# Separate completion semaphores for the two parts of the input load in a gated cross-attention plus mixture-of-experts layer

A Trainium2 kernel in raw Bass, reviewed for correctness before it was run.

## The reference

~~~python
import numpy as np
import jax
import jax.numpy as jnp
def _softmax(x, axis=-1):
    return jax.nn.softmax(x, axis=axis)
def _gelu(x):
    return jax.nn.gelu(x, approximate=True)
def _silu(x):
    return jax.nn.silu(x)
def _sigmoid(x):
    return jax.nn.sigmoid(x)
def _layernorm(x, axis=-1, eps=1e-05):
    m = jnp.mean(x, axis=axis, keepdims=True)
    v = jnp.var(x, axis=axis, keepdims=True)
    return (x - m) / jnp.sqrt(v + eps)
def _scatter_add(tgt, idx, src, axis=0):
    return tgt.at[idx].add(src)
def _segment_sum(src, seg, n):
    return jax.ops.segment_sum(src, seg, n)
kernel_name = 'mk_flamingo_gated_d1_seqx_r8_226d17'
def setup_inputs(seed: int=0):
    np.random.seed(seed)
    _w = jnp.asarray
    def _rec_inputs():
        import jax
        import jax.numpy as jnp
        _rk = jax.random.key(seed)
        x = -0.0003929 + 0.9999 * jax.random.normal(jax.random.fold_in(_rk, 1), (32, 128, 128), jnp.float32)
        _lenS = 128 - jax.random.randint(jax.random.fold_in(_rk, 7), (32,), 0, max(1, 128 // 4) + 1, jnp.int32)
        _lenS2 = 77 - jax.random.randint(jax.random.fold_in(_rk, 8), (32,), 0, max(1, 77 // 4) + 1, jnp.int32)
        _ctx_1024P = jax.random.normal(jax.random.fold_in(_rk, 11), (32, 16, 128), jnp.float32)
        _ctx_1024c = jax.random.dirichlet(jax.random.fold_in(_rk, 511), 0.3 * jnp.ones((16,), jnp.float32), (32, 77))
        _ctx_1024t = jnp.einsum('bsk,bkd->bsd', _ctx_1024c, _ctx_1024P)
        _ctx_1024t = _ctx_1024t * jax.lax.rsqrt(jnp.mean(jnp.square(_ctx_1024t)) + 1e-12) * 0.953939
        ctx_1024 = 2.81802e-05 + 1.00001 * (_ctx_1024t + 0.3 * jax.random.normal(jax.random.fold_in(_rk, 611), (32, 77, 128), jnp.float32))
        _g = jax.random.normal(jax.random.fold_in(_rk, 9001), (2, 1), jnp.float32)
        _g = jnp.sign(_g) * jnp.maximum(jnp.abs(_g), 1.0) + (_g == 0) * 1.0
        g_xattn = _g[0]
        g_ffn = _g[1]
        return (x, ctx_1024, g_xattn, g_ffn)
    x, ctx_1024, g_xattn, g_ffn = _rec_inputs()
    def _L0_xattn_setup():
        import jax, jax.numpy as jnp
        import numpy as np
        B, TQ, TV, H = (8, 256, 256, 128)
        LN_EPS = 1e-05
        key = jax.random.key(seed)
        k1, k2, k3, k4 = jax.random.split(key, 4)
        query = jax.random.normal(k1, (B, TQ, H), dtype=jnp.float32)
        value = jax.random.normal(k2, (B, TV, H), dtype=jnp.float32)
        bound = 1.0 / np.sqrt(2 * H)
        W = jax.random.uniform(k3, (H, 2 * H), minval=-bound, maxval=bound, dtype=jnp.float32)
        b = jax.random.uniform(k4, (H,), minval=-bound, maxval=bound, dtype=jnp.float32)
        gamma = jnp.ones((H,), dtype=jnp.float32)
        beta = jnp.zeros((H,), dtype=jnp.float32)
        return {'query': query, 'value': value, 'W': W, 'b': b, 'gamma': gamma, 'beta': beta}
    _L0_xattn_all = _L0_xattn_setup()
    _L0_xattn_in = {k: v for k, v in _L0_xattn_all.items() if k in ('W', 'b', 'gamma', 'beta')}
    del _L0_xattn_all
    def _L0_ffn_setup():
        import jax, jax.numpy as jnp
        import numpy as np
        B, S, H = (4, 256, 128)
        D = 256
        E = 8
        K = 2
        key = jax.random.key(seed)
        ks = jax.random.split(key, 8)
        w = lambda k, shape: jax.random.normal(k, shape, jnp.float32) * 0.02
        return {'hidden_states': jax.random.normal(ks[0], (B, S, H), jnp.float32), 'gate_w': w(ks[1], (H, E)), 'w_gate': w(ks[2], (E, H, D)), 'w_up': w(ks[3], (E, H, D)), 'w_down': w(ks[4], (E, D, H)), 'ws_gate': w(ks[5], (H, D)), 'ws_up': w(ks[6], (H, D)), 'ws_down': w(ks[7], (D, H))}
    _L0_ffn_all = _L0_ffn_setup()
    _L0_ffn_in = {k: v for k, v in _L0_ffn_all.items() if k in ('gate_w', 'w_gate', 'w_up', 'w_down', 'ws_gate', 'ws_up', 'ws_down')}
    del _L0_ffn_all
    return {'x': x, 'ctx_1024': ctx_1024, 'g_xattn': g_xattn, 'g_ffn': g_ffn, 'L0_xattn_W': _L0_xattn_in['W'], 'L0_xattn_b': _L0_xattn_in['b'], 'L0_xattn_gamma': _L0_xattn_in['gamma'], 'L0_xattn_beta': _L0_xattn_in['beta'], 'L0_ffn_gate_w': _L0_ffn_in['gate_w'], 'L0_ffn_w_gate': _L0_ffn_in['w_gate'], 'L0_ffn_w_up': _L0_ffn_in['w_up'], 'L0_ffn_w_down': _L0_ffn_in['w_down'], 'L0_ffn_ws_gate': _L0_ffn_in['ws_gate'], 'L0_ffn_ws_up': _L0_ffn_in['ws_up'], 'L0_ffn_ws_down': _L0_ffn_in['ws_down']}
def reference(x, ctx_1024, g_xattn, g_ffn, L0_xattn_W, L0_xattn_b, L0_xattn_gamma, L0_xattn_beta, L0_ffn_gate_w, L0_ffn_w_gate, L0_ffn_w_up, L0_ffn_w_down, L0_ffn_ws_gate, L0_ffn_ws_up, L0_ffn_ws_down):
    import jax
    import jax.numpy as jnp
    def _L0_xattn_ref(query, value, W, b, gamma, beta):
        import jax, jax.numpy as jnp
        import numpy as np
        B, TQ, TV, H = (8, 256, 256, 128)
        LN_EPS = 1e-05
        score = jnp.einsum('bqh,bvh->bqv', query, value)
        attn = jax.nn.softmax(score, axis=-1)
        context = jnp.einsum('bqv,bvh->bqh', attn, value)
        combined = jnp.concatenate((context, query), axis=2)
        proj = jnp.einsum('bqk,hk->bqh', combined, W) + b
        mean = jnp.mean(proj, axis=-1, keepdims=True)
        var = jnp.mean(jnp.square(proj - mean), axis=-1, keepdims=True)
        out = (proj - mean) * jax.lax.rsqrt(var + LN_EPS) * gamma + beta
        return out
    def _L0_ffn_ref(hidden_states, gate_w, w_gate, w_up, w_down, ws_gate, ws_up, ws_down):
        import jax, jax.numpy as jnp
        import numpy as np
        B, S, H = (4, 256, 128)
        D = 256
        E = 8
        K = 2
        b, s, h = hidden_states.shape
        x = hidden_states.reshape(-1, h)
        scores = jax.nn.softmax(x @ gate_w, axis=-1)
        topk_w, topk_idx = jax.lax.top_k(scores, K)
        topk_w = topk_w / (jnp.sum(topk_w, axis=-1, keepdims=True) + 1e-20)
        onehot = jax.nn.one_hot(topk_idx, E, dtype=x.dtype)
        w_per_expert = jnp.einsum('nke,nk->ne', onehot, topk_w)
        y = jnp.zeros_like(x)
        for e in range(E):
            hid = jax.nn.silu(x @ w_gate[e]) * (x @ w_up[e])
            y = y + w_per_expert[:, e:e + 1] * (hid @ w_down[e])
        shared = jax.nn.silu(x @ ws_gate) * (x @ ws_up) @ ws_down
        return (y + shared).reshape(b, s, h)
    x = x + jnp.tanh(g_xattn[0]) * _L0_xattn_ref(_layernorm(x, axis=-1), ctx_1024, L0_xattn_W, L0_xattn_b, L0_xattn_gamma, L0_xattn_beta)
    x = x + jnp.tanh(g_ffn[0]) * _L0_ffn_ref(_layernorm(x, axis=-1), L0_ffn_gate_w, L0_ffn_w_gate, L0_ffn_w_up, L0_ffn_w_down, L0_ffn_ws_gate, L0_ffn_ws_up, L0_ffn_ws_down)
    return x
_drawn_inputs = setup_inputs
def setup_inputs(seed=0):
    import zlib
    import numpy as np
    out = dict(_drawn_inputs(seed))
    spreads = {'L0_xattn_gamma': (1.0, 0.2), 'L0_xattn_beta': (0.0, 0.1)}
    factors = {'L0_ffn_gate_w': 8.0,
     'L0_ffn_w_gate': 8.0,
     'L0_ffn_w_up': 8.0,
     'L0_ffn_w_down': 8.0,
     'L0_ffn_ws_gate': 8.0,
     'L0_ffn_ws_up': 8.0,
     'L0_ffn_ws_down': 8.0}
    for name, (base, spread) in spreads.items():
        noise = np.random.default_rng([zlib.crc32(name.encode()), seed]).standard_normal(out[name].shape)
        drawn = base * np.exp(spread * noise) if base else spread * noise
        out[name] = jnp.asarray(drawn.astype(out[name].dtype))
    for name, factor in factors.items():
        out[name] = (out[name] * factor).astype(out[name].dtype)
    return out
~~~

## The kernel before

This version failed with a semaphore race:

~~~text
SemaphoreRace: SP (I-70) increments semaphore 100:x_in from 16 to 32 and is not ordered after DVE (I-709)'s wait for it >= 16, which can be met by SP (I-52) (incremented it to 16) and also by this update: on hardware the wait may pass after either.
~~~

~~~python
from contextlib import ExitStack
import concourse.bass as bass
from concourse import mybir
ALU = mybir.AluOpType
ACT = mybir.ActivationFunctionType
AX = mybir.AxisListType
F32 = mybir.dt.float32
F16 = mybir.dt.float16
P = 128
LN_EPS = 1e-5
TOPK_EPS = 1e-20
ACT_SCALE = 64.0
W_SCALE = 64.0
HID_SCALE = 4.0
def flamingo_gated_layer(nc, x, ctx_kv, g_xattn, g_ffn, W, b, gamma, beta,
                         gate_w, w_gate, w_up, w_down, ws_gate, ws_up, ws_down, out):
    B, S, H = x.shape
    V = ctx_kv.shape[1]
    E, _, D = w_gate.shape
    assert S == P and H == P and D == 2 * P
    T = 4
    G = B // T
    TH = T * H
    TV = T * V
    NE = E + 1
    C = D // P
    UNITS = C * NE
    NBUF = 3
    with ExitStack() as stack:
        def sb(name, shape, dt=F32):
            return stack.enter_context(nc.sbuf_tensor(name, shape, dt))
        def ps(name, shape):
            return stack.enter_context(nc.psum_tensor(name, shape, F32))
        def sem(name):
            return stack.enter_context(nc.semaphore(name))
        ident = sb("ident", [P, P])
        w_rows = sb("w_rows", [P, 2 * H])
        w_ctx_T = sb("w_ctx_T", [P, H])
        w_qry_T = sb("w_qry_T", [P, H])
        gain = sb("gain", [P, TH])
        shift = sb("shift", [P, TH])
        g_raw = sb("g_raw", [P, 2])
        g_tanh = sb("g_tanh", [P, 2])
        ffn_gain = sb("ffn_gain", [P, 1])
        first_code = sb("first_code", [P, T, E])
        w_f32 = sb("w_f32", [P, NE, 3, D])
        w_hi = sb("w_hi", [P, NE, 3, D], F16)
        w_lo = sb("w_lo", [P, NE, 3, D], F16)
        gw_f32 = sb("gw_f32", [P, E])
        gw_hi = sb("gw_hi", [P, E], F16)
        gw_lo = sb("gw_lo", [P, E], F16)
        x_all = sb("x_all", [P, B * H])
        hT_hi = sb("hT_hi", [P, B * S], F16)
        hT_lo = sb("hT_lo", [P, B * S], F16)
        ctx_in = sb("ctx_in", [V, T, H])
        stats = sb("stats", [P, T, 6])
        mean2 = sb("mean2", [P, T])
        mean = sb("mean", [P, T])
        half_diff = sb("half_diff", [P, T])
        sq_sum = sb("sq_sum", [P, T])
        var_eps = sb("var_eps", [P, T])
        rstd = sb("rstd", [P, T])
        minus_half = sb("minus_half", [P, T])
        xn = sb("xn", [P, TH])
        qT = sb("qT", [P, TH])
        cT = sb("cT", [P, TV])
        neg_max = sb("neg_max", [P, T])
        attn = sb("attn", [P, T, V])
        attn_sum = sb("attn_sum", [P, T])
        attn_rec = sb("attn_rec", [P, T])
        attnT = sb("attnT", [V + 1, TH])
        ctxW = sb("ctxW", [V + 1, TH])
        pn = sb("pn", [P, TH])
        pg = sb("pg", [P, TH])
        xs = sb("xs", [P, TH])
        x1 = sb("x1", [P, TH])
        hn = sb("hn", [P, TH])
        logit = sb("logit", [P, T, E])
        top = sb("top", [P, T])
        code = sb("code", [P, T, E])
        best = sb("best", [P, T])
        one1 = sb("one1", [P, T, E])
        logit2 = sb("logit2", [P, T, E])
        one2 = sb("one2", [P, T, E])
        picked = sb("picked", [P, T, E])
        below_top = sb("below_top", [P, T, E])
        expo = sb("expo", [P, T, E])
        chosen = sb("chosen", [P, T, E])
        sum_all = sb("sum_all", [P, T])
        sum_two = sb("sum_two", [P, T])
        weight = sb("weight", [P, T, E])
        silu = sb("silu", [P, C, TH])
        hid = sb("hid", [P, C, TH])
        hid_hi = sb("hid_hi", [P, NBUF, C, TH], F16)
        hid_lo = sb("hid_lo", [P, NBUF, C, TH], F16)
        gate_ps = [ps(f"gate_ps{c}", [P, TH]) for c in range(C)]
        up_ps = [ps(f"up_ps{c}", [P, TH]) for c in range(C)]
        y_ps = [ps(f"y_ps{i}", [P, TH]) for i in range(2)]
        bank_a = ps("bank_a", [P, 512])
        bank_b = ps("bank_b", [P, 512])
        x_in = sem("x_in")
        ctx_landed = sem("ctx_landed")
        small_in = sem("small_in")
        w_chunks = [(0, 1), (1, 3), (3, 6), (6, 9)]
        w_in = [sem(f"w_in{i}") for i in range(len(w_chunks))]
        ident_ready = sem("ident_ready")
        consts_ready = sem("consts_ready")
        tanh_ready = sem("tanh_ready")
        gain_ready = sem("gain_ready")
        w_T_in_ps = sem("w_T_in_ps")
        w_T_ready = sem("w_T_ready")
        w_hi_ready = sem("w_hi_ready")
        w_lo_ready = sem("w_lo_ready")
        dve_step = sem("dve_step")
        pool_step = sem("pool_step")
        var_ready = sem("var_ready")
        rstd_ready = sem("rstd_ready")
        xn_ready = sem("xn_ready")
        xT_in_ps = sem("xT_in_ps")
        ctxT_in_ps = sem("ctxT_in_ps")
        qT_ready = sem("qT_ready")
        cT_ready = sem("cT_ready")
        score_in_ps = sem("score_in_ps")
        ctxW_in_ps = sem("ctxW_in_ps")
        max_ready = sem("max_ready")
        ctxW_ready = sem("ctxW_ready")
        exp_ready = sem("exp_ready")
        attn_ready = sem("attn_ready")
        attnT_in_ps = sem("attnT_in_ps")
        attnT_ready = sem("attnT_ready")
        proj_in_ps = sem("proj_in_ps")
        pn_ready = sem("pn_ready")
        x1_ready = sem("x1_ready")
        hn_ready = sem("hn_ready")
        hT_in_ps = sem("hT_in_ps")
        hT_hi_ready = sem("hT_hi_ready")
        hT_lo_ready = sem("hT_lo_ready")
        logit_in_ps = sem("logit_in_ps")
        logit_read = sem("logit_read")
        below_ready = sem("below_ready")
        expo_ready = sem("expo_ready")
        gate_in_ps = sem("gate_in_ps")
        up_in_ps = sem("up_in_ps")
        silu_ready = sem("silu_ready")
        hid_ready = sem("hid_ready")
        hid_hi_ready = sem("hid_hi_ready")
        hid_lo_ready = sem("hid_lo_ready")
        y_in_ps = sem("y_in_ps")
        y_added = sem("y_added")
        stored = sem("stored")
        x_d = x.rearrange("b p h -> p b h")
        out_d = out.rearrange("b p h -> p b h")
        ctx_d = ctx_kv.rearrange("b v h -> v b h")
        x_v = x_all[:, :].rearrange("p (b h) -> p b h", h=H)
        block = stack.enter_context(nc.Block())
        def tile_cols(t, n=H):
            return slice(t * n, (t + 1) * n)
        def parts(t, e):
            return w_hi[:, e, t, :], w_lo[:, e, t, :]
        @block.sync
        def _(sp):
            sp.dma_start(x_v[:, 0:T, :], x_d[:, 0:T, :]).then_inc(x_in, 16)
            sp.dma_start(ctx_in[:, :, :], ctx_d[:, 0:T, :]).then_inc(ctx_landed, 16)
            sp.dma_start(w_rows[:, :], W).then_inc(small_in, 16)
            sp.dma_start(g_raw[:, 0:1], g_xattn.partition_broadcast(P)).then_inc(small_in, 16)
            sp.dma_start(g_raw[:, 1:2], g_ffn.partition_broadcast(P)).then_inc(small_in, 16)
            sp.dma_start(gw_f32[:, :], gate_w).then_inc(small_in, 16)
            for t in range(T):
                sp.dma_start(gain[:, tile_cols(t)], gamma.partition_broadcast(P)).then_inc(small_in, 16)
                sp.dma_start(shift[:, tile_cols(t)], beta.partition_broadcast(P)).then_inc(small_in, 16)
                sp.dma_start(ctxW[V:V + 1, tile_cols(t)], b.unsqueeze(0)).then_inc(small_in, 16)
            sp.dma_start(x_v[:, T:B, :], x_d[:, T:B, :]).then_inc(x_in, 16)
            def load_ctx(a):
                sp.wait_ge(ctxT_in_ps, a)
                sp.dma_start(ctx_in[:, :, :], ctx_d[:, bass.ts(a, T), :]).then_inc(ctx_landed, 16)
            def store(g):
                sp.wait_ge(y_added, NE * (g + 1))
                sp.dma_start(out_d[:, bass.ts(g, T), :], x_v[:, bass.ts(g, T), :]).then_inc(stored, 16)
            load_ctx(1)
            with sp.Fori(0, G - 2) as g:
                load_ctx(g + 2)
                store(g)
            store(G - 2)
            store(G - 1)
            sp.wait_ge(stored, 16 * G)
        @block.gpsimd
        def _(pool):
            pool.memset(ident[:, :], 0.0).then_inc(pool_step, 1)
            for e in range(E):
                last = pool.memset(first_code[:, :, e:e + 1], float(E - e))
            last.then_inc(consts_ready, 1)
            pool.memset(minus_half[:, :], -0.5).then_inc(consts_ready, 1)
            pool.memset(attnT[:, :], 1.0).then_inc(consts_ready, 1)
            pool.wait_ge(consts_ready, 3)
            pool.wait_ge(pool_step, 1)
            pool.affine_select(out=ident[:, :], in_=ident[:, :], compare_op=ALU.not_equal, fill=1.0,
                               base=0, pattern=[[-1, P]], channel_multiplier=1).then_inc(ident_ready, 1)
            def rstd_pow(a, n):
                pool.wait_ge(var_ready, 3 * a + n + 1)
                pool.tensor_tensor(rstd[:, :], var_eps[:, :], minus_half[:, :], ALU.pow).then_inc(rstd_ready, 1)
            def residual(a):
                k = 1 + 2 * a
                if isinstance(a, int) and a == 0:
                    pool.wait_ge(gain_ready, 2)
                    pool.wait_ge(x_in, 16)
                pool.tensor_tensor(xs[:, :], x_all[:, bass.ts(a, TH)], shift[:, :], ALU.add).then_inc(pool_step, 1)
                pool.wait_ge(pn_ready, a + 1)
                pool.tensor_tensor(pg[:, :], pn[:, :], gain[:, :], ALU.mult).then_inc(pool_step, 1)
                pool.wait_ge(pool_step, k + 2)
                if not (isinstance(a, int) and a == 0):
                    pool.wait_ge(y_added, NE * (a - 1) + 1)
                pool.tensor_tensor(x1[:, :], xs[:, :], pg[:, :], ALU.add).then_inc(x1_ready, 1)
            def hid_low(g, k, c):
                s = NE * g + k
                u = C * s + c
                pool.wait_ge(hid_hi_ready, u + 1)
                pool.tensor_tensor(hid_lo[:, k % NBUF, c, :], hid[:, c, :], hid_hi[:, k % NBUF, c, :],
                                   ALU.subtract).then_inc(hid_lo_ready, 1)
            rstd_pow(0, 0)
            rstd_pow(0, 1)
            residual(0)
            rstd_pow(0, 2)
            hid_low(0, 0, 0)
            def body(g, last=False):
                for k in range(1, NE if last else NE + 1):
                    hid_low(g, k - 1, 1)
                    if not last:
                        if k == 1:
                            rstd_pow(g + 1, 0)
                        if k == 5:
                            rstd_pow(g + 1, 1)
                        if k == 6:
                            residual(g + 1)
                        if k == 7:
                            rstd_pow(g + 1, 2)
                    hid_low(g, k, 0)
                if last:
                    hid_low(g, NE - 1, 1)
            pool.wait_ge(x_in, 32)
            with pool.Fori(0, G - 1) as g:
                body(g)
            body(G - 1, last=True)
        @block.scalar
        def _(act):
            for n, (lo, hi) in enumerate(w_chunks):
                if lo == 0:
                    act.dma_start(w_f32[:, 0, 0, :], ws_gate).then_inc(w_in[n], 16)
                    act.dma_start(w_f32[:, 0, 1, :], ws_up).then_inc(w_in[n], 16)
                    act.dma_start(w_f32[:, 0, 2, :],
                                  ws_down.rearrange("(p c) h -> p (c h)", c=C)).then_inc(w_in[n], 16)
                else:
                    act.dma_start(w_f32[:, lo:hi, 0, :],
                                  w_gate[lo - 1:hi - 1].rearrange("e h d -> h e d")).then_inc(w_in[n], 16)
                    act.dma_start(w_f32[:, lo:hi, 1, :],
                                  w_up[lo - 1:hi - 1].rearrange("e h d -> h e d")).then_inc(w_in[n], 16)
                    act.dma_start(w_f32[:, lo:hi, 2, :],
                                  w_down[lo - 1:hi - 1].rearrange("e (p c) h -> p e (c h)", c=C)).then_inc(w_in[n], 16)
            act.wait_ge(small_in, 16 * (4 + 3 * T))
            act.activation(g_tanh[:, :], g_raw[:, :], ACT.Tanh).then_inc(tanh_ready, 1)
            def evac_T(a):
                act.wait_ge(xT_in_ps, a + 1)
                if not (isinstance(a, int) and a == 0):
                    act.wait_ge(proj_in_ps, a)
                act.copy(qT[:, :], bank_a[:, :]).then_inc(qT_ready, 1)
                act.wait_ge(ctxT_in_ps, a + 1)
                act.copy(cT[:, :], bank_b[:, 0:TV]).then_inc(cT_ready, 1)
            def softmax_exp(a):
                act.wait_ge(max_ready, a + 1)
                for t in range(T):
                    ins = act.activation(attn[:, t, :], bank_a[:, tile_cols(t, V)], ACT.Exp,
                                         bias=neg_max[:, t:t + 1], accum_out=attn_sum[:, t:t + 1])
                ins.then_inc(exp_ready, 1)
            def evac_attnT(a):
                act.wait_ge(attnT_in_ps, a + 1)
                if isinstance(a, int) and a == 0:
                    act.wait_ge(consts_ready, 3)
                act.copy(attnT[0:V, :], bank_a[0:V, :]).then_inc(attnT_ready, 1)
            def hT_high(a):
                act.wait_ge(hT_in_ps, a + 1)
                act.copy(hT_hi[:, bass.ts(a, TH)], bank_a[:, :]).then_inc(hT_hi_ready, 1)
            def route_exp(a):
                act.wait_ge(below_ready, a + 1)
                act.activation(expo[:, :, :], below_top[:, :, :], ACT.Exp).then_inc(expo_ready, 1)
            def silu_unit(g, k, c):
                s = NE * g + k
                u = C * s + c
                act.wait_ge(gate_in_ps, u + 1)
                if not isinstance(u, int):
                    act.wait_ge(hid_ready, u - 1)
                act.activation(silu[:, c, :], gate_ps[c][:, :], ACT.Silu,
                               scale=1.0 / (ACT_SCALE * W_SCALE)).then_inc(silu_ready, 1)
            def hid_high(g, k, c):
                s = NE * g + k
                u = C * s + c
                act.wait_ge(hid_ready, u + 1)
                if not isinstance(s, int) or s >= NBUF:
                    act.wait_ge(y_in_ps, NE * g + max(k - NBUF + 1, 0))
                act.copy(hid_hi[:, k % NBUF, c, :], hid[:, c, :]).then_inc(hid_hi_ready, 1)
            evac_T(0)
            act.wait_ge(w_in[0], 48)
            act.mul(w_hi[:, 0, :, :], w_f32[:, 0, :, :], W_SCALE).then_inc(w_hi_ready, 1)
            act.mul(gw_hi[:, :], gw_f32[:, :], W_SCALE).then_inc(w_hi_ready, 1)
            softmax_exp(0)
            evac_attnT(0)
            for n, (lo, hi) in enumerate(w_chunks[1:]):
                act.wait_ge(w_in[n + 1], 48)
                for e in range(lo, hi):
                    act.mul(w_hi[:, e, :, :], w_f32[:, e, :, :], W_SCALE).then_inc(w_hi_ready, 1)
            hT_high(0)
            route_exp(0)
            silu_unit(0, 0, 0)
            silu_unit(0, 0, 1)
            hid_high(0, 0, 0)
            def body(g, last=False):
                for k in range(1, NE if last else NE + 1):
                    silu_unit(g, k, 0)
                    hid_high(g, k - 1, 1)
                    if not last:
                        if k == 2:
                            evac_T(g + 1)
                        if k == 3:
                            softmax_exp(g + 1)
                        if k == 4:
                            evac_attnT(g + 1)
                        if k == 8:
                            hT_high(g + 1)
                    silu_unit(g, k, 1)
                    hid_high(g, k, 0)
                    if k == NE:
                        route_exp(g + 1)
                if last:
                    hid_high(g, NE - 1, 1)
            with act.Fori(0, G - 1) as g:
                body(g)
            body(G - 1, last=True)
        @block.vector
        def _(dve):
            chain = {"base": 0, "n": 0}
            def link(ins):
                chain["n"] += 1
                ins.then_inc(dve_step, 1)
                dve.wait_ge(dve_step, chain["base"] + chain["n"])
            def norm_stats(src, scale=1.0):
                for t in range(T):
                    ins = dve.bn_stats(stats[:, t, :], src(t))
                link(ins)
                m_even, m_odd = stats[:, :, 1], stats[:, :, 4]
                dve.tensor_tensor(mean2[:, :], m_even, m_odd, ALU.add)
                dve.tensor_tensor(half_diff[:, :], m_even, m_odd, ALU.subtract)
                link(dve.tensor_tensor(sq_sum[:, :], stats[:, :, 2], stats[:, :, 5], ALU.add))
                dve.tensor_scalar(mean[:, :], mean2[:, :], 0.5, None, ALU.mult)
                link(dve.tensor_tensor(half_diff[:, :], half_diff[:, :], half_diff[:, :], ALU.mult))
                link(dve.scalar_tensor_tensor(out=sq_sum[:, :], in0=half_diff[:, :], scalar=H / 4,
                                              in1=sq_sum[:, :], op0=ALU.mult, op1=ALU.add))
                dve.tensor_scalar(var_eps[:, :], sq_sum[:, :], 1.0 / (H * scale * scale),
                                  LN_EPS / (scale * scale), ALU.mult, ALU.add).then_inc(var_ready, 1)
            def normalise(dst, src):
                for t in range(T):
                    ins = dve.tensor_scalar(dst[:, tile_cols(t)], src(t), mean[:, t:t + 1],
                                            rstd[:, t:t + 1], ALU.subtract, ALU.mult)
                return ins
            def x_tile(a):
                return lambda t: x_all[:, bass.ds(a * TH + t * H, H)]
            def norm_x(a):
                dve.wait_ge(rstd_ready, 3 * a + 1)
                if not (isinstance(a, int) and a == 0):
                    dve.wait_ge(xT_in_ps, a)
                normalise(xn, x_tile(a)).then_inc(xn_ready, 1)
            def row_max(a):
                dve.wait_ge(score_in_ps, a + 1)
                dve.tensor_reduce(neg_max[:, :], bank_a[:, 0:TV].rearrange("p (t v) -> p t v", v=V),
                                  AX.X, ALU.max, negate=True).then_inc(max_ready, 1)
            def evac_ctxW(a):
                dve.wait_ge(ctxW_in_ps, a + 1)
                dve.tensor_copy(ctxW[0:V, :], bank_b[0:V, :]).then_inc(ctxW_ready, 1)
            def attn_div(a):
                dve.wait_ge(exp_ready, a + 1)
                link(dve.reciprocal(attn_rec[:, :], attn_sum[:, :]))
                for t in range(T):
                    ins = dve.tensor_scalar(attn[:, t, :], attn[:, t, :], attn_rec[:, t:t + 1], None, ALU.mult)
                ins.then_inc(attn_ready, 1)
            def proj_tile(t):
                return bank_b[:, tile_cols(t)]
            def x1_tile(t):
                return x1[:, tile_cols(t)]
            def stats_proj(a):
                dve.wait_ge(proj_in_ps, a + 1)
                norm_stats(proj_tile)
            def norm_proj(a):
                dve.wait_ge(rstd_ready, 3 * a + 2)
                normalise(pn, proj_tile).then_inc(pn_ready, 1)
            def stats_x1(a):
                dve.wait_ge(x1_ready, a + 1)
                norm_stats(x1_tile, ACT_SCALE)
            def norm_x1(a):
                dve.wait_ge(rstd_ready, 3 * a + 3)
                if not (isinstance(a, int) and a == 0):
                    dve.wait_ge(hT_in_ps, a)
                normalise(hn, x1_tile).then_inc(hn_ready, 1)
            def hT_low(a):
                dve.wait_ge(hT_hi_ready, a + 1)
                cols = bass.ts(a, TH)
                dve.tensor_tensor(hT_lo[:, cols], bank_a[:, :], hT_hi[:, cols],
                                  ALU.subtract).then_inc(hT_lo_ready, 1)
            def over(v):
                return v[:, :].unsqueeze(2).to_broadcast([P, T, E])
            def route_pick(a):
                dve.wait_ge(logit_in_ps, a + 1)
                dve.tensor_scalar(logit[:, :, :], bank_b[:, 0:T * E].rearrange("p (t e) -> p t e", e=E),
                                  1.0 / (ACT_SCALE * W_SCALE), None, ALU.mult).then_inc(logit_read, 1)
                dve.wait_ge(logit_read, a + 1)
                link(dve.tensor_reduce(top[:, :], logit[:, :, :], AX.X, ALU.max))
                dve.tensor_tensor(below_top[:, :, :], logit[:, :, :], over(top),
                                  ALU.subtract).then_inc(below_ready, 1)
                link(dve.tensor_tensor(code[:, :, :], logit[:, :, :], over(top), ALU.is_ge))
                link(dve.tensor_tensor(code[:, :, :], code[:, :, :], first_code[:, :, :], ALU.mult))
                link(dve.tensor_reduce(best[:, :], code[:, :, :], AX.X, ALU.max))
                link(dve.tensor_tensor(one1[:, :, :], first_code[:, :, :], over(best), ALU.is_equal))
                link(dve.scalar_tensor_tensor(out=logit2[:, :, :], in0=one1[:, :, :], scalar=-1e30,
                                              in1=logit[:, :, :], op0=ALU.mult, op1=ALU.add))
                link(dve.tensor_reduce(top[:, :], logit2[:, :, :], AX.X, ALU.max))
                link(dve.tensor_tensor(code[:, :, :], logit2[:, :, :], over(top), ALU.is_ge))
                link(dve.tensor_tensor(code[:, :, :], code[:, :, :], first_code[:, :, :], ALU.mult))
                link(dve.tensor_reduce(best[:, :], code[:, :, :], AX.X, ALU.max))
                link(dve.tensor_tensor(one2[:, :, :], first_code[:, :, :], over(best), ALU.is_equal))
                link(dve.tensor_tensor(picked[:, :, :], one1[:, :, :], one2[:, :, :], ALU.add))
            def route_weights(a):
                dve.wait_ge(expo_ready, a + 1)
                dve.tensor_reduce(sum_all[:, :], expo[:, :, :], AX.X, ALU.add)
                link(dve.tensor_tensor(chosen[:, :, :], expo[:, :, :], picked[:, :, :], ALU.mult))
                link(dve.tensor_reduce(sum_two[:, :], chosen[:, :, :], AX.X, ALU.add))
                link(dve.scalar_tensor_tensor(out=sum_two[:, :], in0=sum_all[:, :], scalar=TOPK_EPS,
                                              in1=sum_two[:, :], op0=ALU.mult, op1=ALU.add))
                link(dve.reciprocal(sum_two[:, :], sum_two[:, :]))
                link(dve.tensor_scalar(sum_two[:, :], sum_two[:, :], ffn_gain[:, 0:1], None, ALU.mult))
                link(dve.tensor_tensor(weight[:, :, :], chosen[:, :, :], over(sum_two), ALU.mult))
            def hid_unit(g, k, c):
                s = NE * g + k
                u = C * s + c
                dve.wait_ge(up_in_ps, u + 1)
                dve.wait_ge(silu_ready, u + 1)
                if not isinstance(u, int) or u >= C:
                    dve.wait_ge(hid_lo_ready, u - 1)
                dve.scalar_tensor_tensor(out=hid[:, c, :], in0=up_ps[c][:, :],
                                         scalar=HID_SCALE / (ACT_SCALE * W_SCALE), in1=silu[:, c, :],
                                         op0=ALU.mult, op1=ALU.mult).then_inc(hid_ready, 1)
            def add_y(g, k):
                s = NE * g + k
                dve.wait_ge(y_in_ps, s + 1)
                if not isinstance(s, int) or s > 0:
                    dve.wait_ge(y_added, s)
                if k == 0:
                    ins = dve.scalar_tensor_tensor(out=x_all[:, bass.ts(g, TH)], in0=y_ps[0][:, :],
                                                   scalar=ffn_gain[:, 0:1], in1=x1[:, :], op0=ALU.mult, op1=ALU.add)
                else:
                    for t in range(T):
                        xt = x_tile(g)(t)
                        ins = dve.scalar_tensor_tensor(out=xt, in0=y_ps[k % 2][:, tile_cols(t)],
                                                       scalar=weight[:, t, k - 1:k], in1=xt,
                                                       op0=ALU.mult, op1=ALU.add)
                ins.then_inc(y_added, 1)
            dve.wait_ge(x_in, 16)
            norm_stats(x_tile(0))
            norm_x(0)
            dve.wait_ge(tanh_ready, 1)
            dve.tensor_scalar(gain[:, :], gain[:, :], g_tanh[:, 0:1], None, ALU.mult).then_inc(gain_ready, 1)
            dve.tensor_scalar(shift[:, :], shift[:, :], g_tanh[:, 0:1], None, ALU.mult).then_inc(gain_ready, 1)
            link(dve.tensor_scalar(ffn_gain[:, :], g_tanh[:, 1:2], 1.0 / (HID_SCALE * W_SCALE), None, ALU.mult))
            dve.wait_ge(w_T_in_ps, 1)
            dve.tensor_copy(w_ctx_T[:, :], y_ps[0][:, 0:H])
            dve.tensor_copy(w_qry_T[:, :], y_ps[0][:, H:2 * H]).then_inc(w_T_ready, 1)
            def weight_low(dst, src, high, n):
                dve.wait_ge(w_hi_ready, n)
                return dve.scalar_tensor_tensor(out=dst, in0=src, scalar=W_SCALE, in1=high,
                                                op0=ALU.mult, op1=ALU.subtract)
            weight_low(w_lo[:, 0, :, :].rearrange("p a d -> p (a d)"), w_f32[:, 0, :, :].rearrange("p a d -> p (a d)"),
                       w_hi[:, 0, :, :].rearrange("p a d -> p (a d)"), 1).then_inc(w_lo_ready, 1)
            weight_low(gw_lo[:, :], gw_f32[:, :], gw_hi[:, :], 2).then_inc(w_lo_ready, 1)
            row_max(0)
            evac_ctxW(0)
            attn_div(0)
            stats_proj(0)
            norm_proj(0)
            stats_x1(0)
            norm_x1(0)
            for e in range(1, NE):
                weight_low(w_lo[:, e, :, :].rearrange("p a d -> p (a d)"),
                           w_f32[:, e, :, :].rearrange("p a d -> p (a d)"),
                           w_hi[:, e, :, :].rearrange("p a d -> p (a d)"), 2 + e).then_inc(w_lo_ready, 1)
            hT_low(0)
            route_pick(0)
            dve.wait_ge(x_in, 32)
            hid_unit(0, 0, 0)
            hid_unit(0, 0, 1)
            def body(g, last=False):
                for k in range(1, NE if last else NE + 1):
                    if k == 1:
                        route_weights(g)
                    hid_unit(g, k, 0)
                    if not last:
                        if k == 1:
                            norm_stats(x_tile(g + 1))
                        if k == 3:
                            row_max(g + 1)
                            evac_ctxW(g + 1)
                        if k == 4:
                            attn_div(g + 1)
                        if k == 5:
                            stats_proj(g + 1)
                        if k == 7:
                            stats_x1(g + 1)
                        if k == 8:
                            hT_low(g + 1)
                    hid_unit(g, k, 1)
                    if not last:
                        if k == 1:
                            norm_x(g + 1)
                        if k == 5:
                            norm_proj(g + 1)
                        if k == 7:
                            norm_x1(g + 1)
                    add_y(g, k - 1)
                    if k == NE:
                        route_pick(g + 1)
                if last:
                    add_y(g, NE - 1)
            before = chain["n"]
            per_body = 31
            with dve.Fori(0, G - 1) as g:
                chain["base"], chain["n"] = before + g * per_body, 0
                body(g)
                assert chain["n"] == per_body, chain["n"]
            chain["base"], chain["n"] = before + (G - 1) * per_body, 0
            body(G - 1, last=True)
        @block.tensor
        def _(pe):
            def transpose_in(a):
                pe.wait_ge(xn_ready, a + 1)
                if not (isinstance(a, int) and a == 0):
                    pe.wait_ge(hT_lo_ready, a)
                for t in range(T):
                    ins = pe.transpose(bank_a[:, tile_cols(t)], xn[:, tile_cols(t)], ident[:, :])
                ins.then_inc(xT_in_ps, 1)
                pe.wait_ge(ctx_landed, 16 * (a + 1))
                if not (isinstance(a, int) and a == 0):
                    pe.wait_ge(logit_read, a)
                for t in range(T):
                    ins = pe.transpose(bank_b[:, tile_cols(t, V)], ctx_in[:, t, :], ident[0:V, 0:V])
                ins.then_inc(ctxT_in_ps, 1)
            def scores(a):
                pe.wait_ge(qT_ready, a + 1)
                pe.wait_ge(cT_ready, a + 1)
                for t in range(T):
                    ins = pe.matmul(bank_a[:, tile_cols(t, V)], qT[:, tile_cols(t)], cT[:, tile_cols(t, V)],
                                    start=True, stop=True)
                ins.then_inc(score_in_ps, 1)
                for t in range(T):
                    ins = pe.matmul(bank_b[0:V, tile_cols(t)], cT[:, tile_cols(t, V)], w_ctx_T[:, :],
                                    start=True, stop=True)
                ins.then_inc(ctxW_in_ps, 1)
            def transpose_attn(a):
                pe.wait_ge(attn_ready, a + 1)
                for t in range(T):
                    ins = pe.transpose(bank_a[0:V, tile_cols(t)], attn[:, t, :], ident[:, :])
                ins.then_inc(attnT_in_ps, 1)
            def project(a):
                pe.wait_ge(attnT_ready, a + 1)
                pe.wait_ge(ctxW_ready, a + 1)
                for t in range(T):
                    pe.matmul(bank_b[:, tile_cols(t)], attnT[:, tile_cols(t)], ctxW[:, tile_cols(t)],
                              start=True, stop=False)
                    ins = pe.matmul(bank_b[:, tile_cols(t)], qT[:, tile_cols(t)], w_qry_T[:, :],
                                    start=False, stop=True)
                ins.then_inc(proj_in_ps, 1)
            def transpose_h(a):
                pe.wait_ge(hn_ready, a + 1)
                for t in range(T):
                    ins = pe.transpose(bank_a[:, tile_cols(t)], hn[:, tile_cols(t)], ident[:, :])
                ins.then_inc(hT_in_ps, 1)
            def route_logits(a):
                pe.wait_ge(hT_lo_ready, a + 1)
                for t in range(T):
                    cols = bass.ds(a * TH + t * S, S)
                    o = bank_b[:, tile_cols(t, E)]
                    pe.matmul(o, hT_hi[:, cols], gw_hi[:, :], start=True, stop=False)
                    pe.matmul(o, hT_hi[:, cols], gw_lo[:, :], start=False, stop=False)
                    ins = pe.matmul(o, hT_lo[:, cols], gw_hi[:, :], start=False, stop=True)
                ins.then_inc(logit_in_ps, 1)
            def gate_up(g, k, c):
                s = NE * g + k
                u = C * s + c
                cols = bass.ts(g + 1 if k == NE else g, TH)
                if k == NE and c == 0:
                    pe.wait_ge(hT_lo_ready, g + 2)
                e = k % NE
                for part, bank, free, done in ((0, gate_ps[c], silu_ready, gate_in_ps),
                                               (1, up_ps[c], hid_ready, up_in_ps)):
                    wh, wl = parts(part, e)
                    if not isinstance(u, int) or u >= C:
                        pe.wait_ge(free, u - 1)
                    pe.matmul(bank[:, :], wh[:, c:D:C], hT_hi[:, cols], start=True, stop=False)
                    pe.matmul(bank[:, :], wh[:, c:D:C], hT_lo[:, cols], start=False, stop=False)
                    pe.matmul(bank[:, :], wl[:, c:D:C], hT_hi[:, cols], start=False,
                              stop=True).then_inc(done, 1)
            def down(g, k):
                s = NE * g + k
                wh, wl = parts(2, k)
                o = y_ps[k % 2]
                pe.wait_ge(hid_lo_ready, C * (s + 1))
                if k == 0:
                    if not isinstance(s, int):
                        pe.wait_ge(y_added, s)
                elif not isinstance(s, int) or s >= 2:
                    pe.wait_ge(y_added, s - 1)
                for t in range(T):
                    for c in range(C):
                        hh = hid_hi[:, k % NBUF, c, tile_cols(t)]
                        hl = hid_lo[:, k % NBUF, c, tile_cols(t)]
                        pe.matmul(o[:, tile_cols(t)], hh, wh[:, tile_cols(c, P)], start=(c == 0), stop=False)
                        pe.matmul(o[:, tile_cols(t)], hh, wl[:, tile_cols(c, P)], start=False, stop=False)
                        ins = pe.matmul(o[:, tile_cols(t)], hl, wh[:, tile_cols(c, P)], start=False,
                                        stop=(c == C - 1))
                ins.then_inc(y_in_ps, 1)
            pe.wait_ge(ident_ready, 1)
            pe.wait_ge(small_in, 16 * (4 + 3 * T))
            pe.transpose(y_ps[0][:, 0:H], w_rows[:, 0:H], ident[:, :])
            pe.transpose(y_ps[0][:, H:2 * H], w_rows[:, H:2 * H], ident[:, :]).then_inc(w_T_in_ps, 1)
            transpose_in(0)
            pe.wait_ge(w_T_ready, 1)
            scores(0)
            transpose_attn(0)
            project(0)
            transpose_h(0)
            pe.wait_ge(w_lo_ready, 1 + NE)
            route_logits(0)
            gate_up(0, 0, 0)
            gate_up(0, 0, 1)
            def body(g, last=False):
                for k in range(1, NE if last else NE + 1):
                    gate_up(g, k, 0)
                    if not last:
                        if k == 2:
                            transpose_in(g + 1)
                        if k == 3:
                            scores(g + 1)
                        if k == 4:
                            transpose_attn(g + 1)
                        if k == 5:
                            project(g + 1)
                        if k == 8:
                            transpose_h(g + 1)
                        if k == 9:
                            route_logits(g + 1)
                    gate_up(g, k, 1)
                    down(g, k - 1)
                if last:
                    down(g, NE - 1)
            with pe.Fori(0, G - 1) as g:
                body(g)
            body(G - 1, last=True)
_INS = ["x", "ctx_1024", "g_xattn", "g_ffn", "L0_xattn_W", "L0_xattn_b", "L0_xattn_gamma", "L0_xattn_beta",
        "L0_ffn_gate_w", "L0_ffn_w_gate", "L0_ffn_w_up", "L0_ffn_w_down", "L0_ffn_ws_gate", "L0_ffn_ws_up",
        "L0_ffn_ws_down"]
def kernel(**inputs):
    import numpy as _np
    import concourse.bacc as _bacc
    from concourse import mybir as _mybir
    from concourse.bass_utils import run_bass_kernel_spmd as _run
    nc = _bacc.Bacc("TRN2", target_bir_lowering=False, num_devices=1)
    arrays, args = {}, []
    for name in _INS:
        a = _np.ascontiguousarray(inputs[name])
        arrays[f"in_{name}"] = a
        args.append(nc.dram_tensor(f"in_{name}", a.shape, _mybir.dt.from_np(a.dtype), kind="ExternalInput").ap())
    shape = inputs["x"].shape
    args.append(nc.dram_tensor("out_0", shape, _mybir.dt.float32, kind="ExternalOutput").ap())
    flamingo_gated_layer(nc, *args)
    r = _run(nc, [arrays], core_ids=[0])
    return r.results[0]["out_0"]
~~~

## The change

The kernel keeps all of x in SBUF and loads it in two DMAs: the first four batches, which the prologue needs at once, and the other twenty-eight, which the group loop needs later. The change gives the second DMA a semaphore of its own, `x_rest_in`. Each wait then names the one transfer it depends on. DVE and Pool wait for `x_in` before they touch group 0 and for `x_rest_in` before they enter the loop over groups.

~~~diff
--- before.py
+++ after.py
@@ -98,8 +98,9 @@
         y_ps = [ps(f"y_ps{i}", [P, TH]) for i in range(2)]
         bank_a = ps("bank_a", [P, 512])
         bank_b = ps("bank_b", [P, 512])
         x_in = sem("x_in")
+        x_rest_in = sem("x_rest_in")
         ctx_landed = sem("ctx_landed")
         small_in = sem("small_in")
         w_chunks = [(0, 1), (1, 3), (3, 6), (6, 9)]
         w_in = [sem(f"w_in{i}") for i in range(len(w_chunks))]
@@ -168,9 +169,9 @@
             for t in range(T):
                 sp.dma_start(gain[:, tile_cols(t)], gamma.partition_broadcast(P)).then_inc(small_in, 16)
                 sp.dma_start(shift[:, tile_cols(t)], beta.partition_broadcast(P)).then_inc(small_in, 16)
                 sp.dma_start(ctxW[V:V + 1, tile_cols(t)], b.unsqueeze(0)).then_inc(small_in, 16)
-            sp.dma_start(x_v[:, T:B, :], x_d[:, T:B, :]).then_inc(x_in, 16)
+            sp.dma_start(x_v[:, T:B, :], x_d[:, T:B, :]).then_inc(x_rest_in, 16)
             def load_ctx(a):
                 sp.wait_ge(ctxT_in_ps, a)
                 sp.dma_start(ctx_in[:, :, :], ctx_d[:, bass.ts(a, T), :]).then_inc(ctx_landed, 16)
             def store(g):
@@ -235,9 +236,9 @@
                             rstd_pow(g + 1, 2)
                     hid_low(g, k, 0)
                 if last:
                     hid_low(g, NE - 1, 1)
-            pool.wait_ge(x_in, 32)
+            pool.wait_ge(x_rest_in, 16)
             with pool.Fori(0, G - 1) as g:
                 body(g)
             body(G - 1, last=True)
         @block.scalar
@@ -488,9 +489,9 @@
                            w_f32[:, e, :, :].rearrange("p a d -> p (a d)"),
                            w_hi[:, e, :, :].rearrange("p a d -> p (a d)"), 2 + e).then_inc(w_lo_ready, 1)
             hT_low(0)
             route_pick(0)
-            dve.wait_ge(x_in, 32)
+            dve.wait_ge(x_rest_in, 16)
             hid_unit(0, 0, 0)
             hid_unit(0, 0, 1)
             def body(g, last=False):
                 for k in range(1, NE if last else NE + 1):
~~~

## The check

The check is the build for the chip, then a run in the instruction-level simulator with its race detector on. The run must end, and the outputs must be finite and agree with the reference within bounds. The ways it can end:

A. it passes
B. a data race: two accesses to the same memory (SBUF, PSUM or DRAM) that nothing orders, a PSUM bank conflict among them
C. a semaphore race: a wait that different increments can meet, or an increment or clear that is not ordered with a wait and can change what the wait sees
D. deadlock or hang: instructions wait on each other for ever, whether the build finds the cycle, the simulator stops, or the run times out
E. NaN or inf turns up in an output or on the way
F. wrong values: finite, but they differ from the reference by more than the check allows
G. a read of memory that was never written or still holds another tile's data, or an access out of bounds
H. the build refuses the kernel: no space, an operand or instruction that the hardware rules do not allow, or a check of the builder such as low-precision accumulation
I. the chip stops the program with an error

## The review, before the run

Numbers used: B=32, T=4, G=8, V=77, NE=9, C=2, NBUF=3.

**The changed semaphores.** `x_in` now has one increment (16), awaited by DVE and by Pool in `residual(0)`. `x_rest_in` has one increment, awaited by DVE before `hid_unit(0, 0, 0)` and by Pool before its `Fori`. Columns of groups 1..7 are first read in `norm_stats(x_tile(g + 1))` and `residual(g + 1)`, both after those waits. SP's stores follow through `y_added`. No wait for 32 on `x_in` is left.

**Other DMA semaphores.**
- `small_in`: 4+12 DMAs, awaited only at 256.
- `w_in[n]`: three DMAs each, awaited at 48.
- `ctx_landed`: each reload follows `sp.wait_ge(ctxT_in_ps, a)`, so it is ordered after PE's wait for the previous value.
- `stored`: awaited once, at 128.

None has the fault reported before.

**PSUM.** All eight banks are in use.
- `bank_a`: xT, scores, attnT and hT are separated by `qT_ready`, `attn_ready`, `hn_ready` and `hT_lo_ready`.
- `bank_b`: ctxT, ctxW, proj and logits are separated by `cT_ready`, `ctxW_ready`, `hT_lo_ready` and `logit_read`.
- `gate_ps` and `up_ps` wait for `silu_ready` and `hid_ready` at u-1, which is the reader of unit u-2.

**Least trusted place.** In `down`, k==0 waits for `y_added` only `if not isinstance(s, int)`. In the last body g=7 is an int, so `down(7, 0)` (s=63) skips the wait. It writes `y_ps[0]`, which `down(6, 8)` filled and `add_y(6, 8)` reads.

PE's `hid_ready` wait of 128 does not cover that read, because `hid_unit(6, 9, 1)` precedes `add_y(6, 8)` on DVE. Another path does:
1. DVE runs `route_pick(7)` after `add_y(6, 8)` and raises `below_ready` to 8.
2. ACT's `route_exp(7)` waits for that before `hid_high(7, 0, 1)`.
3. Pool's `hid_low(7, 0, 1)` then raises `hid_lo_ready` to 128.
4. `down(7, 0)` waits for exactly 128.

The order holds.

`silu_unit` likewise skips its `hid_ready` wait for int u. ACT's earlier `hid_high(g, k-1, c)` has already waited for `hid_ready` 2(s-1)+c+1, which equals u-1. This holds across the loop boundary too: `hid_high(6, 9, 0)` waits for 127, and `silu_unit(7, 1, 0)` needs 127.

**hid slots.** 9 is a multiple of 3, so k%3 equals s%3 even at k=9. Reuse needs `y_in_ps` ≥ s-2. The code waits for `NE * g + max(k - NBUF + 1, 0)`, which is that or stronger. The stronger case, k=0, needs `down(g-1, 8)`, which PE issues before the `gate_up(g, 1, 0)` that ACT has already consumed. Pool's `hid_lo` writes inherit the wait through `hid_hi_ready`. DVE rewrites `hid` after `hid_lo_ready` u-1.

**Pool and DVE chains.** `pool_step` is 1 after the ident memset, then 2+2a and 3+2a; the wait is k+2 = 3+2a. `x1` is rewritten after `y_added` ≥ 9(a-1)+1, its last reader. `var_eps`, `mean` and `rstd` alternate through `var_ready` and `rstd_ready`. Links per body are 6+12+1+12 = 31, as asserted. `first_code` reaches DVE through `rstd_ready`. Dependent small DVE ops go through `link`.

**Deadlock.** Following k=1..9 on all five engines, each mid-unit wait is met by work placed earlier. `rstd_pow` sits after the `hid_low` that DVE's next unit needs. The reload of `ctx_in` for group g+2 is issued during body g. At g=0 no awaited value is negative.

**Layout and numerics.** Gate columns `c:D:C` match the `(p c)` split of the down weights. The H/4 term combines the even and odd statistics correctly. Scales cancel: 64·64 in gate and up, 4·64 in `ffn_gain`. The dropped low·low term is about 2^-22 relative, so a flipped top-2 choice among 4096 tokens is unlikely. Scaled fp16 values stay far below the range limit. The bias row and the ones row are initialised before use.

**Build.** The earlier version reached the simulator; this one adds one semaphore and no memory.

Chances: A 84%, B 5%, C 3%, D 2%, E 1%, F 3%, G 1%, H 1%, I 0%.

Forecast: A

## The result

The version passed the check.

## Why

**The reported fault.** The earlier version put two DMAs on `x_in`, with DVE waiting for 16 while the second could already be in flight. The tool named that wait as one that either update can meet. The Trainium skill's page "DMA: Bandwidth & Descriptors" explains why: a DMA raises its semaphore by parts as its engines finish. Parts of the second transfer could therefore complete the 16 before the first had landed.

Now `x_in` gets 16 in all and `x_rest_in` gets 16 in all. `pool.wait_ge(x_in, 16)` names the same semaphore, and the split covers it too. Leaving either old wait for 32 on `x_in` in place would have hung its engine, since `x_in` stops at 16. Dropping the new waits would have left columns of groups 1 to 7 open to a read before they were written.

**Other shared DMA semaphores.** `small_in` counts 4+12 DMAs and is awaited only at 256. Each `w_in[n]` has three DMAs and is awaited at 48. `stored` has eight and is awaited at 128.

`ctx_landed` is awaited at intermediate values, but `sp.wait_ge(ctxT_in_ps, a)` puts each later load behind PE's wait for the one before. Issuing those loads without that wait would bring the old fault back and could also overwrite `ctx_in` in use.

**`y_ps[0]` at the last group.** `down(7, 0)` has s=63, a Python integer, so its `y_added` wait is left out. It still waits for `hid_lo_ready` at 2·64=128.
1. That 128th increment is `hid_low(7, 0, 1)`, which needs `hid_high(7, 0, 1)`.
2. On ACT that follows `route_exp(7)`, which waits for `below_ready` at 8.
3. DVE raises `below_ready` to 8 in `route_pick(7)`, after `add_y(6, 8)` has read the bank.

The order thus rests on where `route_exp` stands. With `route_exp(7)` placed after `hid_high(7, 0, 1)` on ACT, this chain would be gone.

**`silu` without its wait.** In the last body `silu_unit` also skips its wait. The `hid_high` before it on ACT, for the previous k and the same c, has already waited for `hid_ready` at u-1.

**`hid_hi` and `hid_lo` slots.** Nine steps of s per group is a multiple of `NBUF` = 3, so `k % NBUF` stays in step across groups. The wait `NE * g + max(k - NBUF + 1, 0)` is at least s-2, which frees the slot used three steps of s earlier. With `NBUF = 2` the slot index would break step at each new group, and the c=0 half written at k=9 would go to slot 1 while `down(g + 1, 0)` reads slot 0.

**Accumulation in a shared bank.** In `down`, t is the outer loop and c the inner. Each column tile's group is finished before the next `start=(c == 0)`. By the page "PSUM — Partial Sum Buffer" of the Trainium skill, a first matmul clears the written-bits of the whole bank over the quadrants it writes. With c outside t, later starts would clear the bits of open groups, and in every column tile but the last the first c=1 product would overwrite the c=0 sum. The three-term groups in `route_logits` are closed one after another in the same way.

**DVE self-waits.** Each body inside the `Fori` adds 6+12+1+12=31 to `dve_step`, and `assert chain["n"] == per_body` checks this at build.

**Not settled.** The pass covers the inputs of that run and prints no error figure, so the margin of the fp16 hi/lo splitting is unknown. None of the slips above was run, apart from the shared `x_in`. The single pass does not show which of several overlapping waits are needed.

## On a chip

The pass does not show how ScalarE's `Exp`, `Tanh` and `Silu` come out on silicon. The Trainium skill's page "ScalarE: Activation LUTs" says they are table fits with an error budget, 400 ULP for `exp`. The top-2 choice uses logits computed downstream of one such `Exp`, so its error could tip a near tie away from the reference's choice. That last point is inferred from the code; no chip run is shown.

## The review in hindsight

The forecast was right. The deciding steps were two. The first was the count that leaves one increment and one value on each of `x_in` and `x_rest_in`, together with the finding that `ctx_landed` is reused only behind `ctxT_in_ps`. The second was following `down(7, 0)` past its missing wait, through `route_exp(7)` and `hid_low(7, 0, 1)`, to the `hid_lo_ready` value of 128, instead of stopping at the missing line.

There are two small flaws. The review calls k=0 "the stronger case" of the `hid_high` wait, but k=1 is also stronger: it waits for 9g where s-2 is 9g-1. The same argument covers both.

The review orders the PSUM banks between engines, but it never checks the order of `start` flags among groups that share one bank in `down`, `project` and `route_logits`. The loop order makes these safe. A sentence on it would have closed a way to finite wrong values on a chip.

## What to carry to other kernels

When DMAs share a semaphore, check that each `wait_ge` is for their full total, or that each later DMA is issued behind a wait for the earlier value; where neither holds, giving each its own semaphore cures it. After such a split, search every engine for waits on the old total, because they can no longer be met.

Where a wait is left out for integer arguments in a peeled last trip, trace the whole chain that replaces it, with numbers. For several accumulation groups in one PSUM bank, check that each is finished before the next one's first matmul.
